# A change to a kernel

A Trainium2 kernel in raw Bass. Each change is traced through the code before it is run; then its result is given, and at the end why.

## The inputs

From the reference program:

~~~python
kernel_name = 'mk_gnn_preln_d4_gnn_r16_37f8c3'
~~~

The reference program's inputs, by name, type and shape:

~~~text
x: float32 [3125, 64]
src: int32 [103125]
dst: int32 [103125]
edge_attr_32: float32 [103125, 32]
edge_attr_64: float32 [103125, 64]
edge_weight: float32 [103125]
edge_weight_n2: float32 [103125]
L0_gnn_W: float32 [64, 64]
L0_gnn_b: float32 [64]
L0_gnn_deg_coeff: float32 [2]
L0_gnn_coeff_param: float32 [3]
L0_gnn_scale_param: float32 [1]
L1_gnn_We: float32 [32, 64]
L1_gnn_be: float32 [64]
L1_gnn_W1: float32 [64, 64]
L1_gnn_b1: float32 [64]
L1_gnn_W2: float32 [64, 64]
L1_gnn_b2: float32 [64]
L1_gnn_eps_gin: float32 []
L1_gnn_gamma: float32 [64]
L1_gnn_beta: float32 [64]
L2_gnn_node_ln_w: float32 [64]
L2_gnn_node_ln_b: float32 [64]
L2_gnn_node_W: float32 [32, 64]
L2_gnn_node_b: float32 [32]
L2_gnn_edge_ln_w: float32 [64]
L2_gnn_edge_ln_b: float32 [64]
L2_gnn_edge_W: float32 [32, 64]
L2_gnn_edge_b: float32 [32]
L2_gnn_red_ln_w: float32 [64]
L2_gnn_red_ln_b: float32 [64]
L2_gnn_red_W: float32 [64, 64]
L2_gnn_red_b: float32 [64]
L3_gnn_W_l: float32 [64, 384]
L3_gnn_W_r: float32 [64, 384]
L3_gnn_att: float32 [6, 64]
L3_gnn_bias: float32 [64]
~~~

## The kernel

This version passes the check below. Parts that the changes do not touch are left out, as marked.

~~~python
import numpy as np
from contextlib import ExitStack, contextmanager
import concourse.bass as bass
from concourse import mybir
F32 = mybir.dt.float32
I32 = mybir.dt.int32
F16 = mybir.dt.float16
BF16 = mybir.dt.bfloat16
ALU = mybir.AluOpType
ACT = mybir.ActivationFunctionType
AX = mybir.AxisListType.X
DVE = mybir.EngineType.DVE
SP = mybir.EngineType.SP
# ... lines 14 to 17 left out
B = 8
# ... lines 19 to 25 left out
TAKEN = GROUP - 1
# ... lines 27 to 30 left out
PB = 2 * B
# ... lines 32 to 47 left out
class Ctx:
# ... lines 49 to 56 left out
    def sem(self, name):
        self.used.append(self.nc.alloc_semaphore(self.phase + name))
        return self.used[-1]
    def sems(self, *names):
        return [self.sem(n) for n in names]
# ... lines 62 to 70 left out
    pass
class Chain:
    def __init__(self, engine, sem):
        self.engine, self.sem, self.count = engine, sem, 0
    def __call__(self, ins):
        self.count += 1
        ins.then_inc(self.sem, 1)
        self.engine.wait_ge(self.sem, self.count)
def pairs(engine, body):
    body(0, False)
    with engine.Fori(1, PAIRS - 1) as t:
        body(t, False)
    body(PAIRS - 1, True)
def by_parity(engine, body):
    for t in (0, 1, 2):
        body(t, t % 2, t // 2)
    with engine.Fori(1, PAIRS // 2 - 1) as u:
        body(2 * u + 1, 1, u)
        body(2 * u + 2, 0, u + 1)
    for t in (PAIRS - 2, PAIRS - 1):
        body(t, t % 2, t // 2)
def by_groups(engine, body):
    body(0)
    with engine.Fori(1, GROUPS // 2 - 1) as u:
        body(u)
    body(GROUPS // 2 - 1)
def live(n):
    return not isinstance(n, int) or n < USED
def batch_starts(nc, k, engine, n):
    return nc.values_load_multi_w_load_instructions(
        k.dst_i[0:1, bass.ds(n * B, B)], [engine], min_val=0, max_val=N,
        skip_runtime_bounds_check_because="dst is a node's number, 0 to N - 1, or N in the padding")[1]
def empty(last, h):
    return last and h >= USED - (BATCHES - 2)
def used_batch(t, h):
    return not empty(not more(t, 1), h)
def behind_one(t, q, m, h):
    return (t, 1, q, m) if h == 0 else (t + 1, 0, 1 - q, m + q)
def live_group(t, m, b):
    return not isinstance(t, int) or GROUP * (m + (b == TAKEN)) + TAKEN < USED
def rounds(b):
# ... lines 112 to 117 stand in the diff
    body(0, True, False)
    with engine.Fori(1, PAIRS - 1) as t:
        body(t, False, False)
    body(PAIRS - 1, False, True)
def wait_past(engine, sem, value):
    if not isinstance(value, int) or value > 0:
        engine.wait_ge(sem, value)
def over(ap, n):
    return ap.unsqueeze(2).to_broadcast([ap.shape[0], ap.shape[1], n])
def rows_over(ap, n):
    return ap.unsqueeze(1).to_broadcast([ap.shape[0], n, ap.shape[1]])
def tiles3(ap, a=B):
    return ap.rearrange("p (a b) -> p a b", a=a)
def setup(nc, k, ins):
    with Ctx(nc, "setup_") as c:
        loaded, chain_s, pool_s, act_s, z_ready, soft_ready, done, x_loaded = c.sems(
            "params_loaded", "dve_step", "pool_step", "act_step",
            "softplus_arg_ready", "softplus_parts_ready", "fold_in_psum", "x_loaded")
        zero_ready, zero_stored, run_ready, run_stored, blocks_ready = c.sems(
            "zeros_ready", "zeros_stored", "src_numbers_ready", "src_numbers_stored", "blocks_cleared")
        hT_ready, hTs_ready, wh_ready, wh_copied, nsq_ready, nrm_ready, table_stored, h_ready, ident_ready, folds_ready, cleared, rows_ready = c.sems(
            "hT_in_psum", "hT_ready", "wh_in_psum", "wh_copied", "norm_square_ready", "norm_ready", "table_stored",
            "h_ready", "ident_ready", "fold_factors_ready", "sums_cleared",
            "node_row_ready")
        nsq = c.sb("nsq", [P, NB])
        hT = c.sb("h_t", [D + 1, NPAD])
        ps = c.ps("node_ps", [P, 7 * 512])
        fold = c.ps("fold_ps", [P, 512])
        chunks = [range(b, min(NB, b + 4)) for b in range(0, NB, 4)]
        banks = [range(b, min(NB, b + 8)) for b in range(0, NB, 8)]
        wh_ps = tiles3(ps[:, 0:NB * D], NB)
        def cols(blocks):
            return slice(blocks[0] * P, (blocks[-1] + 1) * P)
        def rows(blocks):
            return slice(blocks[0], blocks[-1] + 1)
        zeros = c.sb("zeros", [H * B, P])
        w2 = c.sb("deg_v", [P, TILES])
        norm = Norm(c, k)
        run_i = c.sb("src_run_i", [P, TILES], I32)
        run_h = c.sb("src_run_h", [P, TILES], F16)
        half_h = c.sb("src_in_half", [P, TILES], F16)
        side_h = c.sb("src_side", [P, 2, TILES], F16)
        half_ready = c.sem("src_halves_ready")
# ... lines 161 to 167 left out
        loads = [
            (k.vectors[:, :], ins["vectors"].partition_broadcast(P)),
            (k.src_i[:, :], ins["src_t"]), (k.dst_i[:, :], ins["dst_t"]),
# ... lines 171 to 188 left out
        with nc.Block() as block:
# ... lines 190 to 280 left out
            def _(dve):
# ... lines 282 to 292 left out
                dve.sem_inc(ident_ready, 1)
# ... lines 294 to 332 left out
                dve.sem_inc(folds_ready, 1)
# ... lines 334 to 623 left out
def node3(nc, k):
    with Ctx(nc, "node3_") as c:
# ... lines 626 to 630 left out
        with nc.Block() as block:
# ... lines 632 to 643 left out
            def _(dve):
# ... lines 645 to 656 left out
                dve.sem_inc(h_ready, 1)
# ... lines 658 to 733 left out
class Gather:
    def __init__(self, c, k, table, slot, free, buffers=4):
        self.k, self.table, self.slot, self.free, self.buffers = k, table, slot, free, buffers
        self.idx = [c.sb(f"gather_idx{b}", [P, B], I32) for b in range(4)]
        self.gate = c.sem("pool_gate")
        self.idx_loaded = [c.sem(f"idx_loaded{b}") for b in range(4)]
        self.gathered = [c.sem(f"gathered{b}") for b in range(4)]
    def load(self, sp, t, h, q, m):
# ... lines 742 to 744 left out
        wait_past(sp, self.gathered[b], B * 16 * m)
        sp.dma_start(self.idx[b][:, :], self.k.src_t[:, bass.ds(t * 2 * B + h * B, B)]
                     ).then_inc(self.idx_loaded[b], 16)
    def gather(self, nc, pool, t, h, q, m, kept=None):
# ... lines 749 to 751 left out
        pool.wait_ge(self.idx_loaded[b], 16 * (m + 1))
# ... lines 753 to 755 left out
        pool.sem_inc(self.gate, 1)
        for j in range(B):
            nc.gpsimd.indirect_dma_start(
                self.slot(b, j), None, self.table[:, :],
                bass.IndirectOffsetOnAxis(ap=self.idx[b][:, j:j + 1], axis=0)).then_inc(self.gathered[b], 16)
    def first(self, nc, pool, h):
        pool.wait_ge(self.idx_loaded[h], 16)
        for j in range(B):
            nc.gpsimd.indirect_dma_start(
                self.slot(h, j), None, self.table[:, :],
                bass.IndirectOffsetOnAxis(ap=self.idx[h][:, j:j + 1], axis=0)).then_inc(self.gathered[h], 16)
    def loop(self, nc, pool, kept=None, begun=False):
        def body(t, q, m):
            if begun and isinstance(t, int) and t == 0:
                return
            for h in (0, 1):
                if used_batch(t, h):
                    self.gather(nc, pool, t, h, q, m, kept)
        by_parity(pool, body)
def window_starts(nc, k, engine, t, h):
    return nc.values_load_multi_w_load_instructions(
        k.dst_i[0:1, bass.ds(t * 2 * B + h * B, B)], [engine], min_val=0, max_val=N,
        skip_runtime_bounds_check_because="dst is a node's number, 0 to N - 1, or N in the padding")[1]
def onehot(dve, k, out, t, h, row):
    a = row.shape[1]
    own = k.dst_rel[:, bass.ds(t * 2 * B + h * B, B)].unsqueeze(2).unsqueeze(3)
    return dve.tensor_tensor(out.rearrange("p b (a w) -> p b a w", a=a), own.to_broadcast([P, B, a, P // a]),
                             row.unsqueeze(1).to_broadcast([P, B, a, P // a]), ALU.is_equal)
def sums_by_block(k, acc, half):
    at = slice(half * D, (half + 1) * D)
    to = k.sums_t[at, :].rearrange("p (b q) -> p q b", q=P)
    flat = acc[at, :, :].rearrange("p a b -> p (a b)")
    n, end = half * MID, (half + 1) * MID
    while n < end:
        q, b = divmod(n, NB)
        whole = (end - n) // NB if b == 0 else 0
        size = whole * NB if whole else min(NB - b, end - n)
        piece = flat[:, n - half * MID:n - half * MID + size]
        if whole:
            yield to[:, q:q + whole, :], size, piece.rearrange("p (q b) -> p q b", b=NB)
        else:
            yield to[:, q, b:b + size], size, piece
        n += size
def edge0(nc, k):
    BY_ACT = (3, 7, 11, 15)
    BY_DVE = tuple(j for j in range(PB) if j not in BY_ACT)
    NA, NV = len(BY_ACT), len(BY_DVE)
    RING_A, RING_V = 2, 8
    PARTS = ((0, 6), (6, 11), (11, PB))
    CHUNKS = [(o, min(512, MID - o)) for o in range(0, MID, 512)]
    with Ctx(nc, "edge0_") as c:
        idx = [c.sb(f"gather_idx{q}", [P, PB], I32) for q in (0, 1)]
        g = [c.sb(f"src_rows{q}", [P, PB, WH]) for q in (0, 1)]
        win = [c.sb(f"window{q}", [P, PB, WH]) for q in (0, 1)]
        drow = [c.sb(f"dst_row{h}", [P, ROWS], I32) for h in (0, 1)]
        oht = [c.sb(f"onehot_t{h}", [P, ROWS]) for h in (0, 1)]
        wcs = [c.sb(f"dst_rows{q}", [P, PB, WH]) for q in (0, 1)]
        col = [c.sb(f"src_col{q}", [P, PB]) for q in (0, 1)]
        mag = [c.sb(f"magnitude{q}", [P, PB]) for q in (0, 1)]
        neg = [c.sb(f"minus_magnitude{q}", [P, PB]) for q in (0, 1)]
        halves = [c.sb(f"halves{q}", [P, PB, 2, 2, D], F16) for q in (0, 1)]
        v = c.sb("weighted", [P, PB, 2, D])
        ring_v = [c.sb(f"onehot_src{r}", [P, MID], BF16) for r in range(RING_V)]
        ring_a = [c.sb(f"onehot_src_act{r}", [P, MID], BF16) for r in range(RING_A)]
        away = c.sb("distance", [P, MID], F16)
        prod = k.local[:, 0:PB, :]
        s = c.sb("small", [P, 12, PB])
        by_half = c.sb("scale_by_half", [P, PB, 2])
# ... lines 824 to 830 stand in the diff
         all_summed, copied) = c.sems(
            "onehot_t_ready", "dst_rows_in_psum", "dst_rows_read", "hi_ready", "lo_ready",
            "onehot_src_ready", "onehot_src_act_ready", "onehot_src_used", "onehot_src_act_used",
            "distance_done", "all_summed", "sums_copied")
        (prod_done, dot_done, norms_done, col_done, floor_done, recip_done, sim_done, pos_done, neg_done,
         signed_done, size_done, mag_done, minus_done, lift_done, scale_done, part_done, split_done, v_done) = c.sems(
            "prod_done", "dot_done", "norms_done", "col_done", "floor_done", "recip_done", "sim_done",
            "pos_done", "neg_done", "signed_done", "size_done", "mag_done", "minus_magnitude_done",
            "lift_done", "scale_done", "upper_half_done", "scale_split", "v_done")
        gate = c.sem("pool_gate")
        def parts_of(n):
            return wc_ps[:, 0:n * WH].rearrange("p (b d) -> p b d", d=WH)
        def slot_v(q, j):
            return ring_v[(NV * q + BY_DVE.index(j)) % RING_V]
        def slot_a(j):
            return ring_a[BY_ACT.index(j) % RING_A]
# ... lines 847 to 861 stand in the diff
                by_parity(sp, body)
            @block.gpsimd
            def _(pool):
                def body(t, q, m):
                    pool.wait_ge(idx_loaded[q], 16 * (m + 1))
                    wait_past(pool, prod_done, t - 1)
# ... lines 868 to 876 stand in the diff
                def expand(t, q, m, part):
                    a, b = PARTS[part]
                    pe.wait_ge(win_loaded[q], 16 * PB * (m + 1))
                    pe.wait_ge(oht_ready, 2 * t + 1 + (b > B))
                    wait_past(pe, wc_read, 3 * t + part)
                    out = parts_of(b - a)
                    for j in range(a, b):
                        mm = pe.matmul(out[:, j - a, :], oht[j // B][:, j % B * P:(j % B + 1) * P],
                                       win[q][:, j, :], start=True, stop=True)
                    mm.then_inc(wc_ready, 1)
                def add_up(t, q, j):
                    if j in BY_ACT:
                        a = BY_ACT.index(j)
                        pe.wait_ge(hot_a, NA * t + a + 1)
                        hot, used = slot_a(j), used_a
                    else:
                        pe.wait_ge(hot_v, NV * t + BY_DVE.index(j) + 1)
                        hot, used = slot_v(q, j), used_v
                    first = isinstance(t, int) and t == 0 and j == 0
                    for a in (0, 1):
                        for i, (o, w) in enumerate(CHUNKS):
                            mm = pe.matmul(acc[:, i, 0:w], halves[q][:, j, a, :, :].rearrange("p h d -> p (h d)"),
                                           hot[:, o:o + w], start=first and a == 0, stop=False)
                    mm.then_inc(used, 1)
                for t in (0, 1):
                    for part in range(3):
                        expand(t, t, 0, part)
                def body(t, q, m):
                    pe.wait_ge(lo_ready, t + 1)
                    for j in range(tiles_of(t)):
                        add_up(t, q, j)
                        if j in (1, 5, 9) and more(t, 2):
                            expand(t + 2, q, m + 1, j // 4)
                by_parity(pe, body)
                for i, (o, w) in enumerate(CHUNKS):
                    mm = pe.matmul(acc[:, i, 0:w], k.nothing[:, :], ring_v[0][:, o:o + w],
                                   start=False, stop=True)
                mm.then_inc(all_summed, 1)
            @block.scalar
            def _(act):
                def rows(t, q, part):
                    a, b = PARTS[part]
                    act.wait_ge(wc_ready, 3 * t + part + 1)
                    wait_past(act, v_done, t - 1)
                    act.activation(wcs[q][:, a:b, :], parts_of(b - a), ACT.Copy).then_inc(wc_read, 1)
                def one(t, q, a):
                    j = BY_ACT[a]
                    act.wait_ge(col_done, t + 1)
                    wait_past(act, hot_a, NA * t + a)
                    act.activation(away[:, :], k.node_row[:, :], ACT.Abs, bias=col[q][:, j:j + 1],
                                   scale=-1.0).then_inc(away_done, 1)
                    act.wait_ge(away_done, NA * t + a + 1)
                    act.wait_ge(minus_done, t + 1)
                    wait_past(act, used_a, NA * t + a + 1 - RING_A)
                    act.activation(slot_a(j)[:, :], away[:, :], ACT.Relu, bias=mag[q][:, j:j + 1],
                                   scale=neg[q][:, j:j + 1]).then_inc(hot_a, 1)
                for t in (0, 1):
                    for part in range(3):
                        rows(t, t, part)
                one(0, 0, 0)
                def body(t, q, m):
                    for a in (1, 2, 3):
                        if more(t, 2):
                            rows(t + 2, q, a - 1)
                        if BY_ACT[a] < tiles_of(t):
                            one(t, q, a)
                    if more(t, 1):
                        one(t + 1, 1 - q, 0)
                by_parity(act, body)
                act.wait_ge(all_summed, 1)
                for rows, n, cols in sums_by_block(k, acc, 0):
                    last = act.activation(rows, cols, ACT.Copy)
                last.then_inc(copied, 1)
            @block.vector
            def _(dve):
                def spread(t, h):
                    dve.wait_ge(rows_loaded[h], 16 * (t + 1))
                    wait_past(dve, wc_ready, 3 * t - 1 + h)
                    dve.tensor_tensor(tiles3(oht[h][:, :]), tiles3(drow[h][:, :]),
                                      over(k.win_node[:, bass.ds(t * PB + h * B, B)], P),
                                      ALU.is_equal).then_inc(oht_ready, 1)
                def one(t, q, j):
                    if j >= tiles_of(t):
                        return
                    wait_past(dve, used_v, NV * t + BY_DVE.index(j) + 1 - RING_V)
# ... lines 962 to 968 stand in the diff
                def dots(t, q):
                    dve.wait_ge(prod_done, t + 1)
                    dve.tensor_reduce(s[:, 0, :], prod, AX, ALU.add).then_inc(dot_done, 1)
                def both_norms(t, q):
                    dve.tensor_tensor(s[:, 1, :], g[q][:, :, D], wcs[q][:, :, D], ALU.mult).then_inc(norms_done, 1)
                    wait_past(dve, hot_v, NV * (t - 1))
                    wait_past(dve, hot_a, NA * (t - 1))
                    src = k.src_f[:, bass.ds(t * PB, PB)]
                    dve.tensor_scalar(s[:, 11, :], src, 0.0, float(MID), ALU.is_ge, ALU.mult).then_inc(part_done, 1)
                    dve.wait_ge(part_done, t + 1)
                    dve.scalar_tensor_tensor(col[q][:, :], src, float(QUARTER), s[:, 11, :], ALU.add,
                                             ALU.subtract).then_inc(col_done, 1)
                def floored(t):
                    dve.wait_ge(norms_done, t + 1)
                    dve.tensor_scalar(s[:, 2, :], s[:, 1, :], 1e-8, None, ALU.max).then_inc(floor_done, 1)
                def inverted(t):
                    dve.wait_ge(floor_done, t + 1)
                    dve.reciprocal(s[:, 3, :], s[:, 2, :]).then_inc(recip_done, 1)
                def similarity(t):
                    dve.wait_ge(recip_done, t + 1)
                    dve.wait_ge(dot_done, t + 1)
                    dve.tensor_tensor(s[:, 4, :], s[:, 0, :], s[:, 3, :], ALU.mult).then_inc(sim_done, 1)
                def by_sign(t):
                    cols = bass.ds(t * PB, PB)
                    dve.wait_ge(sim_done, t + 1)
                    dve.scalar_tensor_tensor(s[:, 5, :], s[:, 4, :], 0.0, k.w_pos[:, cols], ALU.max,
                                             ALU.mult).then_inc(pos_done, 1)
                    dve.scalar_tensor_tensor(s[:, 6, :], s[:, 4, :], 0.0, k.w_neg[:, cols], ALU.min,
                                             ALU.mult).then_inc(neg_done, 1)
                def signed(t):
                    dve.wait_ge(pos_done, t + 1)
                    dve.wait_ge(neg_done, t + 1)
                    dve.tensor_tensor(s[:, 7, :], s[:, 5, :], s[:, 6, :], ALU.add).then_inc(signed_done, 1)
                def sized(t, q):
                    dve.wait_ge(signed_done, t + 1)
                    dve.tensor_tensor(s[:, 8, :], s[:, 7, :], wcs[q][:, :, D], ALU.mult).then_inc(size_done, 1)
                def power(t, q):
                    dve.wait_ge(size_done, t + 1)
                    dve.tensor_scalar(mag[q][:, :].bitcast(I32), s[:, 8, :].bitcast(I32), EXPONENT, LEAST,
                                      ALU.bitwise_and, ALU.bitwise_or).then_inc(mag_done, 1)
                def minus(t, q):
# ... lines 1010 to 1018 left out
                def split(t):
                    src = k.src_f[:, bass.ds(t * PB, PB)]
# ... lines 1021 to 1024 left out
                def weighted(t, q):
                    dve.wait_ge(split_done, t + 1)
                    dve.tensor_tensor(v[:, :, :, :], wcs[q][:, :, 0:D].unsqueeze(2).to_broadcast([P, PB, 2, D]),
                                      by_half[:, :, :].unsqueeze(3).to_broadcast([P, PB, 2, D]),
                                      ALU.mult).then_inc(v_done, 1)
                def high(t, q):
                    dve.wait_ge(v_done, t + 1)
                    wait_past(dve, used_v, NV * (t - 1))
# ... lines 1033 to 1059 left out
                def body(t, q, m):
                    n, o = t + 1, 1 - q
                    one(t, q, 0)
                    if more(t, 2):
                        spread(t + 2, 0)
                    one(t, q, 1)
                    if more(t, 1):
                        products(n, o, m + q)
                    one(t, q, 2)
                    if more(t, 1):
                        dots(n, o)
                    one(t, q, 4)
                    if more(t, 1):
                        both_norms(n, o)
                    one(t, q, 5)
                    if more(t, 2):
                        spread(t + 2, 1)
                    if more(t, 1):
                        floored(n)
                    one(t, q, 6)
                    if more(t, 1):
                        inverted(n)
                    one(t, q, 8)
                    if more(t, 1):
                        similarity(n)
                    one(t, q, 9)
                    if more(t, 1):
                        by_sign(n)
                    one(t, q, 10)
                    if more(t, 1):
                        signed(n)
                    one(t, q, 12)
                    if more(t, 1):
# ... lines 1093 to 1095 left out
                    if more(t, 1):
# ... lines 1097 to 1101 left out
                    if more(t, 1):
# ... lines 1103 to 1126 left out
    for i, (before, behind) in enumerate([(k.before, k.behind), (k.kept_before, k.kept_behind)]):
# ... lines 1128 to 1141 left out
def edge1(nc, k):
    RING = 13
    PART = [(NB * p // GROUP, NB * (p + 1) // GROUP) for p in range(GROUP)]
    with Ctx(nc, "edge1_") as c:
        idx = [c.sb(f"gather_idx{p}", [P, B], I32) for p in range(TAKEN)]
# ... lines 1147 to 1154 left out
        high_ready = c.sem("high_halves_ready")
# ... lines 1156 to 1159 left out
        row_ready = c.sem("columns_in_psum")
# ... lines 1161 to 1170 left out
        idx_loaded = [c.sem(f"idx_loaded{p}") for p in range(TAKEN)]
        gathered = [c.sem(f"gathered{p}") for p in range(TAKEN)]
        ea_loaded = [c.sem(f"edge_attr_loaded{p}") for p in range(GROUP)]
        srcb_loaded = [c.sem(f"src_loaded{v}") for v in (0, 1)]
        added = [c.sem(f"added{j}") for j in range(B)]
        (oh_ready, m_ready, msg_ready, sums_ready, hot_ready, hot_used, rowsT_ready, prepared,
         gate) = c.sems(
            "onehot_ready", "msg_in_psum", "msg_ready", "sums_in_psum", "onehot_src_ready",
            "onehot_src_used", "src_rows_t_ready", "buffers_prepared", "pool_gate")
        with nc.Block() as block:
            @block.sync
            def _(sp):
                def numbers(gi, v):
                    wait_past(sp, hot_ready, NB * (gi - 1))
                    sp.dma_start(srcb[v][:, :], k.t_src[bass.ds(GROUP * gi + TAKEN, 1), :].to_broadcast([P, ROWS])
                                 ).then_inc(srcb_loaded[v], 16)
                def body(u):
                    for v in (0, 1):
                        gi = 2 * u + v
                        for p in range(TAKEN):
                            if not live(GROUP * gi + p):
                                continue
                            wait_past(sp, gathered[p], 16 * B * gi)
                            sp.dma_start(idx[p][:, :], k.src_t[:, bass.ds((GROUP * gi + p) * B, B)]
                                         ).then_inc(idx_loaded[p], 16)
                        if live(GROUP * gi + GROUP + TAKEN):
                            numbers(gi + 1, 1 - v)
                        for p in range(GROUP):
                            n = GROUP * gi + p
                            if live(n):
                                wait_past(sp, m_ready, n - TAKEN)
                                sp.dma_start(ea[p][:, :], k.ea32[bass.ds(n, 1)].rearrange("a f e -> (a f) e")
                                             ).then_inc(ea_loaded[p], 16)
                numbers(0, 0)
                by_groups(sp, body)
            @block.gpsimd
            def _(pool):
                def body(u):
                    for v in (0, 1):
                        gi = 2 * u + v
                        for p in range(TAKEN):
                            if not live(GROUP * gi + p):
                                continue
                            pool.wait_ge(idx_loaded[p], 16 * (gi + 1))
                            wait_past(pool, m_ready, GROUP * gi + p - TAKEN)
                            pool.sem_inc(gate, 1)
                            for j in range(B):
                                nc.gpsimd.indirect_dma_start(
                                    g[p][:, j, :], None, k.t_h[:, :],
                                    bass.IndirectOffsetOnAxis(ap=idx[p][:, j:j + 1], axis=0)
                                    ).then_inc(gathered[p], 16)
                by_groups(pool, body)
            @block.tensor
            def _(pe):
# ... lines 1225 to 1233 left out
                def messages(gi, v, p):
# ... lines 1235 to 1237 left out
                    if p < TAKEN:
                        pe.wait_ge(gathered[p], 16 * B * (gi + 1))
# ... lines 1240 to 1270 left out
                def body(u):
                    for v in (0, 1):
                        gi = 2 * u + v
                        for p in range(GROUP):
                            b0, b1 = PART[p]
                            one = (gi, v, p + 1) if p < TAKEN else (gi + 1, 1 - v, 0)
                            two = (gi, v, p + 2) if p + 2 < GROUP else (gi + 1, 1 - v, p + 2 - GROUP)
                            ahead = live(GROUP * gi + GROUP + TAKEN)
                            if ahead and p:
                                select(gi + 1, b0, b0 + 2)
                            if live(GROUP * gi + p + 1):
                                sums(*one)
                            if ahead and p:
                                select(gi + 1, b0 + 2, b0 + 4)
                            if live(GROUP * gi + p + 2):
                                messages(*two)
                            if ahead:
                                select(gi + 1, b0 + 4 if p else b0, b1)
# ... lines 1289 to 1310 left out
                def body(u):
                    for v in (0, 1):
                        gi = 2 * u + v
                        for p in range(GROUP):
                            two = (gi, v, p + 2) if p + 2 < GROUP else (gi + 1, 1 - v, p + 2 - GROUP)
                            if live(GROUP * gi + p + 2):
                                relu(*two)
                        if live(GROUP * gi + GROUP + TAKEN):
                            take(gi + 1)
                by_groups(act, body)
            @block.vector
            def _(dve):
# ... lines 1323 to 1328 left out
                def onehot_of(n, h):
                    dve.tensor_tensor(oh[h][:, :, :], over(k.dst_rel[:, bass.ds(n * B, B)], P),
                                      row[:, :, :].to_broadcast([P, B, P]), ALU.is_equal).then_inc(oh_ready, 1)
                def add(n, h, j, base):
# ... lines 1333 to 1337 left out
                    acc = k.acc_both[half, bass.ds(base, P)]
# ... lines 1339 to 1352 left out
                def body(u):
                    for v in (0, 1):
                        gi = 2 * u + v
                        for p in range(GROUP):
                            n, h = GROUP * gi + p, p % 2
                            b0, b1 = PART[p]
                            ahead = live(GROUP * gi + GROUP + TAKEN)
                            if not live(n):
                                continue
                            dve.wait_ge(sums_ready, n + 1)
                            if live(n + 2):
                                onehot_of(n + 2, h)
                            for j, base in enumerate(batch_starts(nc, k, DVE, n)):
                                add(n, h, j, base)
                                if ahead and b0 + j < b1:
                                    hot(gi + 1, 1 - v, u + v, b0 + j)
                by_groups(dve, body)
def edge2(nc, k, cat, ga, catTp_ready):
    with Ctx(nc, "edge2_") as c:
# ... lines 1372 to 1384 left out
        ea_ready = [c.sem(f"edge_attr_loaded{b}") for b in range(4)]
# ... lines 1386 to 1391 left out
        added = [c.sem(f"added{j}") for j in range(B)]
        row_ready = c.sem("columns_in_psum")
# ... lines 1394 to 1412 left out
        with nc.Block() as block:
            @block.sync
            def _(sp):
                def numbers(sp, m):
                    wait_past(sp, hot_ready, HALVED * m)
                    sp.dma_start(half[:, :], k.t_half[bass.ds(GROUP * m + TAKEN, 1), :].to_broadcast([P, ROWS])
                                 ).then_inc(half_loaded, 16)
                def sides(m):
                    wait_past(sp, taken, 2 * m)
                    for i in (0, 1):
                        sp.dma_start(side[i * D:(i + 1) * D, :],
                                     k.t_side[i][bass.ds(GROUP * m + TAKEN, 1), :].to_broadcast([D, ROWS])
# ... lines 1425 to 1427 left out
                numbers(sp, 0)
                for h in (0, 1):
                    ga.load(sp, 1, h, 1, 0)
                def body(t, q, m):
                    for h in (0, 1):
                        if not used_batch(t, h):
                            continue
                        if used_batch(t, h + 1) and not (isinstance(t, int) and 2 * t + h + 1 < 4):
                            tt, hh, qq, mm = behind_one(t, q, m, h)
                            ga.load(sp, tt, hh, qq, mm)
                        b = 2 * q + h
                        wait_past(sp, hep_ready, 2 * t + h - 3)
                        sp.dma_start(ea[b][:, :, :].rearrange("p i e -> p (i e)"), k.ea64[bass.ds(2 * t + h, 1)].rearrange("a f e -> (a f) e")
                                     ).then_inc(ea_ready[b], 16)
                        if b == 2 and not (isinstance(t, int) and t == 1):
                            numbers(sp, m)
                        if b == TAKEN:
                            sides(m)
# ... lines 1446 to 1450 left out
            def _(pe):
# ... lines 1452 to 1483 left out
                pe.sem_inc(catTp_ready, 2)
# ... lines 1485 to 1490 left out
                def body(t, q, m):
                    first = isinstance(t, int) and t == 0
                    for h in (0, 1):
# ... lines 1494 to 1499 left out
                        else:
                            pe.wait_ge(ga.gathered[b], B * 16 * (m + 1))
# ... lines 1502 to 1552 left out
                def body(t, first, last):
                    for h in (0, 1):
                        if empty(last, h):
                            continue
                        n = 2 * t + h + 1
                        act.wait_ge(catTp_ready, n + 2)
                        act.activation(catT[:, :, :], catTp[:, :, :], ACT.Copy).then_inc(catT_ready, 1)
                        if not empty(last, h + 1):
                            act.wait_ge(hep_ready, n + 1)
                            root(hep[:, :, HALF:HALF + D], 0, n + 1, sq1, std1_ready)
                        act.wait_ge(rp_ready, n)
                        root(rp[:, :, D:2 * D], 1, n, sq2, std2_ready)
                ends_apart(act, body)
            @block.vector
            def _(dve):
                dve.sem_inc(added[B - 2], 1)
                dve.sem_inc(added[B - 1], 2)
# ... lines 1570 to 1639 left out
                def add(n, h, t, m=0, hots=range(0)):
                    dve.wait_ge(sums_ready, n)
                    for j, base in enumerate(window_starts(nc, k, DVE, t, h)):
                        dve.wait_ge(added[j - 2], n if j != 1 else n + 1)
                        acc = k.acc[j % 2][0:D + 1, bass.ds(base, P)]
# ... lines 1645 to 1682 left out
def edge3a(nc, k):
    with Ctx(nc, "edge3a_") as c:
# ... lines 1685 to 1696 left out
        rows_ready = [c.sem(f"rows_loaded{h}") for h in (0, 1)]
        win_ready = [c.sem(f"window_loaded{h}") for h in (0, 1)]
        kept = [c.sem(f"rows_kept{b}") for b in range(4)]
        stored = [c.sem(f"scores_stored{h}") for h in (0, 1)]
# ... lines 1701 to 1703 left out
        nums_ready = c.sem("window_nodes_in_psum")
        fetched = c.sem("early_scores_fetched")
        ga = Gather(c, k, k.t_h3, lambda b, j: g[b][:, j, :], hcTp_ready)
        with nc.Block() as block:
            @block.sync
            def _(sp):
                def load(t, h):
# ... lines 1711 to 1713 left out
                    sp.dma_start(drow[h][:, :], k.dst_row[bass.ds(2 * t + h, 1), :].to_broadcast([P, ROWS])
                                 ).then_inc(rows_ready[h], 16)
                    for j, base in enumerate(window_starts(nc, k, SP, t, h)):
                        sp.dma_start(win[h][:, j, :], k.t_h3[bass.ds(base, P), :]
# ... lines 1718 to 1723 left out
                def body(t, q, m):
                    for h in (0, 1):
                        if not used_batch(t, h):
                            continue
                        b = 2 * q + h
                        sp.wait_ge(ga.gathered[b], B * 16 * (m + 1))
                        if more(t, 2):
                            ga.load(sp, t + 2, h, q, m + 1)
                        sp.dma_start(k.kept[bass.ds(2 * t + h, 1)].rearrange("a p (b d) -> (a p) b d", b=B),
                                     g[b][:, :, :]).then_inc(kept[b], 16)
                        if more(t, 1):
                            load(t + 1, h)
# ... lines 1736 to 1759 left out
                sp.wait_ge(ga.idx_loaded[1], 16 * (rounds(1) + 1))
# ... lines 1761 to 1766 left out
            def _(pe):
                pe.sem_inc(hcTp_ready, 2)
                pe.sem_inc(z_ready, 8)
                pe.sem_inc(scTp_ready, 2)
                def turn(n, h, tt, q, m):
# ... lines 1772 to 1775 left out
                    pe.wait_ge(ga.gathered[b], B * 16 * (m + 1))
# ... lines 1777 to 1794 left out
                def body(t, q, m):
                    first = isinstance(t, int) and t == 0
                    for h in (0, 1):
                        if not used_batch(t, h):
                            continue
                        n = 2 * t + h + 1
                        pe.wait_ge(hcT_ready, n + 1)
                        project(n, h, 0)
                        project(n, h, 1)
                        if used_batch(t, h + 1):
                            tt, hh, qq, mm = behind_one(t, q, m, h)
                            turn(n + 1, hh, tt + 1, qq, mm)
                        if not (first and h == 0):
                            turn_scores(n - 1, 1 - h)
                        project(n, h, 2)
                        project(n, h, 3)
# ... lines 1811 to 1813 left out
            def _(act):
                act.sem_inc(hcT_ready, 1)
                act.sem_inc(scT_ready, 1)
# ... lines 1817 to 1820 left out
                def store(n, h, at, tt):
# ... lines 1822 to 1825 left out
                    act.dma_start(k.scores_d[:, bass.ds(at, 1)].rearrange("h a b e -> h (a b) e"),
                                  scT[h][:, :]).then_inc(stored[h], 16)
                turned(1, 0)
                def body(t, first, last):
                    for h in (0, 1):
                        if empty(last, h):
                            continue
                        n = 2 * t + h + 1
                        if not empty(last, h + 1):
                            turned(n + 1, 1 - h)
                        if not (first and h == 0):
                            store(n - 1, 1 - h, 2 * t + h - 1, t - 1 + h)
# ... lines 1838 to 1846 left out
            def _(dve):
                dve.sem_inc(oht_ready, 2)
                dve.sem_inc(terms_ready, 2)
                dve.sem_inc(summed, 4)
                def nodes(n, h, t):
                    dve.wait_ge(oht_ready, n)
                    dve.tensor_copy(nums[:, h, :], k.win_node[:, bass.ds(t * 2 * B + h * B, B)]
# ... lines 1854 to 1878 left out
                def body(t, last):
                    for h in (0, 1):
                        if empty(last, h):
                            continue
                        n = 2 * t + h + 1
                        weigh(n, 0)
                        if not last:
                            nodes(n + 2, h, t + 1)
                        weigh(n, 1)
                        sum_terms(n, h, 0)
                        if not last:
                            onehot_t(n + 2, h, t + 1)
                        weigh(n, 2)
                        weigh(n, 3)
                        sum_terms(n, h, 1)
# ... lines 1894 to 2045 left out
def edge3b(nc, k):
    POOL_T, ACT_T = range(0, 5), range(5, 8)
    with Ctx(nc, "edge3b_") as c:
# ... lines 2049 to 2056 left out
        row_ready = c.sem("columns_in_psum")
        raw_ready = [c.sem(f"alpha_loaded{h}") for h in (0, 1)]
        st_ready = [c.sem(f"rows_loaded{h}") for h in (0, 1)]
# ... lines 2060 to 2062 left out
        summed = [c.sem(f"sums_in_psum{j}") for j in range(B)]
        added = [c.sem(f"added{j}") for j in range(B)]
# ... lines 2065 to 2070 left out
        with nc.Block() as block:
            @block.sync
            def _(sp):
                def body(t, last):
                    for h in (0, 1):
                        if empty(last, h):
                            continue
                        n = 2 * t + h + 1
                        at = bass.ds(2 * t + h, 1)
                        sp.wait_ge(alp_ready, n)
                        sp.dma_start(raw[h][:, :], k.scores_d[:, at].rearrange("h a b e -> h (a b) e")
                                     ).then_inc(raw_ready[h], 16)
                        for used in (hp_pool, hp_act):
                            sp.wait_ge(used, n)
                        sp.dma_start(st[h][:, :, :], k.kept[at].rearrange("a p (b d) -> (a p) b d", b=B)
                                     ).then_inc(st_ready[h], 16)
                pairs(sp, body)
            @block.gpsimd
            def _(pool):
                pool.sem_inc(hp_pool, 2)
                def body(t, last):
                    for h in (0, 1):
                        if empty(last, h):
                            continue
                        n = 2 * t + h + 1
                        pool.wait_ge(st_ready[h], 16 * (t + 1))
                        pool.wait_ge(summed[B - 1], n)
                        pool.wait_ge(al_ready, n)
                        weigh(nc.gpsimd, h, POOL_T).then_inc(hp_pool, 1)
                pairs(pool, body)
            @block.scalar
            def _(act):
                act.sem_inc(hp_act, 2)
                def body(t, last):
                    for h in (0, 1):
                        if empty(last, h):
                            continue
                        n = 2 * t + h + 1
                        act.wait_ge(st_ready[h], 16 * (t + 1))
                        act.wait_ge(summed[B - 1], n)
                        act.wait_ge(al_ready, n)
                        for j in ACT_T:
                            for a in range(H):
                                w = act.activation(hp[h][:, j, a, :], st[h][:, j, :], ACT.Copy,
                                                   scale=al[h][:, a, j:j + 1])
                        w.then_inc(hp_act, 1)
                pairs(act, body)
            @block.tensor
            def _(pe):
                pe.sem_inc(alp_ready, 2)
                pe.sem_inc(summed[B - 1], 2)
# ... lines 2122 to 2126 left out
                def body(t, last):
                    for h in (0, 1):
                        if empty(last, h):
                            continue
                        n = 2 * t + h + 1
                        if not empty(last, h + 1):
                            alphas(1 - h, t + 1 + h)
                        pe.wait_ge(oh_ready, n)
                        pe.wait_ge(hp_pool, n + 2)
                        for j in range(B):
                            if j == ACT_T[0]:
                                pe.wait_ge(hp_act, n + 2)
                            o = (j + 4) % B
                            pe.wait_ge(added[o], n + starts[o] - (j < 4))
                            for i in range(HP):
                                mm = pe.matmul(sums[j % 4][:, i, :],
                                               hp[h][:, j, 2 * i:2 * i + 2, :].rearrange("p a d -> p (a d)"),
                                               oh[h][:, j, :], start=True, stop=True)
                            mm.then_inc(summed[j], 1)
                pairs(pe, body)
            @block.vector
            def _(dve):
                for j in range(B):
                    if starts[j]:
                        dve.sem_inc(added[j], starts[j])
# ... lines 2152 to 2163 left out
                def body(t, last):
                    for h in (0, 1):
                        if empty(last, h):
                            continue
                        n = 2 * t + h + 1
                        if not empty(last, h + 1):
                            prepare(n + 1, 1 - h, t + h)
                        for j, base in enumerate(window_starts(nc, k, DVE, t, h)):
                            dve.wait_ge(summed[j], n + 2 if j == B - 1 else n)
                            dve.wait_ge(added[j - 2], n + starts[j - 2] - (j < 2))
                            acc = acc3[j % 2][:, :, bass.ds(base, P)]
                            dve.tensor_tensor(acc, acc, sums[j % 4][:, :, :], ALU.add).then_inc(added[j], 1)
                pairs(dve, body)
def build(nc, ins, out):
# ... lines 2178 to 2189 left out
    k.src_t, k.dst_row, k.ea32, k.ea64, k.dst_seq = (
        ins["src_t"], ins["dst_row"], ins["ea32"], ins["ea64"], ins["dst_seq"])
    with Ctx(nc) as c:
# ... lines 2193 to 2216 left out
        (k.deg_coeff, k.coeff, k.scale, k.eps_gin, k.be, k.eb, k.gamma, k.beta, k.rb, k.bias3, k.att_row) = (
            k.vectors[:, sum(widths[:i]):sum(widths[:i + 1])] for i in range(len(widths)))
# ... lines 2219 to 2257 left out
        with Ctx(nc, "layers_") as layers:
# ... lines 2259 to 2269 left out
            with Ctx(nc, "table2_") as shared:
                cat = [shared.sb(f"cat{b}", [P, B // 2, 2, D]) for b in range(4)]
                turned = shared.sem("cat_t_in_psum")
# ... lines 2273 to 2282 left out
def kernel(x, src, dst, edge_attr_32, edge_attr_64, edge_weight, edge_weight_n2, L0_gnn_W, L0_gnn_b,
# ... lines 2284 to 2315 left out
    arrays = {
        "x": padded(x, NPAD),
        "src_t": by_tile(src), "dst_t": by_tile(dst, N),
# ... lines 2319 to 2343 left out
~~~

## The check

Each version is built for the chip and then run in the instruction-level simulator with its race detector on. The run must end, and the outputs must be finite and agree with the reference within bounds. A version can fail by a data race, a semaphore race, a deadlock, NaN or inf, wrong values, a read of memory that it has not written, or a refusal by the build. The simulator fills memory that was never written with NaN and refuses most reads of bytes that still belong to an earlier tile.

## Change 1, to the kernel above

~~~diff
--- before.py
+++ after.py
@@ -112,6 +112,8 @@
     return (USED - b + 3) // 4
 def tiles_of(t):
     return min(2 * B, -(-E // P) - t * 2 * B) if isinstance(t, int) else 2 * B
+def half_of(t, h):
+    return max(0, min(B, tiles_of(t) - h * B))
 def more(t, ahead):
     return not isinstance(t, int) or t + ahead < PAIRS
 def ends_apart(engine, body):
@@ -824,7 +826,7 @@
         wc_ps = c.ps("dst_rows_ps", [P, 512])
         acc = c.ps("sums_ps", [P, 4, 512])
         idx_loaded = [c.sem(f"idx_loaded{q}") for q in (0, 1)]
-        gathered = [c.sem(f"gathered{q}") for q in (0, 1)]
+        gathered = [[c.sem(f"gathered{q}_half{h}") for h in (0, 1)] for q in (0, 1)]
         rows_loaded = [c.sem(f"rows_loaded{h}") for h in (0, 1)]
         win_loaded = [c.sem(f"window_loaded{q}") for q in (0, 1)]
         (oht_ready, wc_ready, wc_read, hi_ready, lo_ready, hot_v, hot_a, used_v, used_a, away_done,
@@ -847,15 +849,21 @@
         with nc.Block() as block:
             @block.sync
             def _(sp):
+                def numbers(t, q, m):
+                    for h in (0, 1):
+                        wait_past(sp, gathered[q][h], 16 * B * m)
+                    sp.dma_start(idx[q][:, :], k.src_t[:, bass.ds(t * PB, PB)]).then_inc(idx_loaded[q], 16)
+                numbers(0, 0, 0)
                 def body(t, q, m):
-                    wait_past(sp, gathered[q], 16 * PB * m)
-                    sp.dma_start(idx[q][:, :], k.src_t[:, bass.ds(t * PB, PB)]).then_inc(idx_loaded[q], 16)
+                    if more(t, 1):
+                        numbers(t + 1, 1 - q, m + q)
                     for h in (0, 1):
                         wait_past(sp, oht_ready, 2 * t + h - 1)
                         sp.dma_start(drow[h][:, :], k.dst_row[bass.ds(2 * t + h, 1), :].to_broadcast([P, ROWS])
                                      ).then_inc(rows_loaded[h], 16)
                     wait_past(sp, wc_ready, 3 * t - 3)
                     for h in (0, 1):
+                        sp.wait_ge(gathered[q][h], 16 * (B * m + half_of(t, h)))
                         for j, base in enumerate(window_starts(nc, k, SP, t, h)):
                             sp.dma_start(win[q][:, h * B + j, :], k.t_wh[bass.ds(base, P), :]
                                          ).then_inc(win_loaded[q], 16)
@@ -868,9 +876,12 @@
                     wait_past(pool, norms_done, t - 1)
                     pool.sem_inc(gate, 1)
                     for j in range(tiles_of(t)):
+                        if j % B == 0:
+                            wait_past(pool, used_v, NV * (t - 3) + 5 * j // B + 1)
+                            pool.sem_inc(gate, 1)
                         nc.gpsimd.indirect_dma_start(
                             g[q][:, j, :], None, k.t_wh[:, :],
-                            bass.IndirectOffsetOnAxis(ap=idx[q][:, j:j + 1], axis=0)).then_inc(gathered[q], 16)
+                            bass.IndirectOffsetOnAxis(ap=idx[q][:, j:j + 1], axis=0)).then_inc(gathered[q][j // B], 16)
                 by_parity(pool, body)
             @block.tensor
             def _(pe):
@@ -962,7 +973,8 @@
                     dve.tensor_scalar(slot_v(q, j)[:, :], k.node_row[:, :], col[q][:, j:j + 1],
                                       mag[q][:, j:j + 1], ALU.is_equal, ALU.mult).then_inc(hot_v, 1)
                 def products(t, q, m):
-                    dve.wait_ge(gathered[q], 16 * (PB * m + tiles_of(t)))
+                    for h in (0, 1):
+                        dve.wait_ge(gathered[q][h], 16 * (B * m + half_of(t, h)))
                     dve.wait_ge(wc_read, 3 * t + 3)
                     dve.tensor_tensor(prod, g[q][:, :, 0:D], wcs[q][:, :, 0:D],
                                       ALU.mult).then_inc(prod_done, 1)
~~~

### Trace

1. The diff, hunk by hunk.
 - `half_of(t, h)` is a new helper: the number of tiles in half h of pair t, from 0 to 8.
 - `gathered` goes from two semaphores to four, `gathered[q][h]`.
 - SP: `numbers(t, q, m)` loads `idx[q]`. `numbers(0, 0, 0)` runs first, then body t loads the numbers of pair t + 1. Before the loads into `win[q]`, half h waits on `gathered[q][h]`.
 - Pool: at j = 0 and j = 8 there is a wait on `used_v` and a `sem_inc(gate, 1)`. Gather j increments `gathered[q][j // B]`.
 - DVE: `products` waits on both halves in place of the one count.

2. Which trips does `by_parity` make? It runs 0, 1, 2, then 2u+1 and 2u+2 for u from 1 to PAIRS // 2 - 2 (`pairs` shows that Fori's end is excluded), then PAIRS - 2 and PAIRS - 1. Without repeats this needs PAIRS odd: with 9 the loop gives 3, 4, 5, 6 and the tail 7, 8. The helper existed before and is unchanged. In every trip q = t % 2 and m = t // 2, symbolic trips included: (2u+1, 1, u) and (2u+2, 0, u+1).

3. Are the arguments of the look-ahead right? `numbers(t + 1, 1 - q, m + q)`: t = 0 gives (1, 1, 0), t = 1 gives (2, 0, 1), t = 2 gives (3, 1, 1). The symbolic 2u+1 gives (2u+2, 0, u+1), and 2u+2 gives (2u+3, 1, u+1). The last body has `more(t, 1)` false, so each pair is loaded exactly once. Pool's `idx_loaded[q] >= 16 * (m + 1)` therefore still counts the right load.

4. Can `idx` be overwritten while a gather reads it? `numbers(t + 1)` overwrites what the gathers of pair t - 1 read. It waits for both halves at `16 * B * m`: for pair 2, 128 on each of `gathered[0][0]` and `gathered[0][1]`, which is all 16 gathers of pair 0. A full 16 per DMA is what the Trainium skill's DMA page requires for completion. No gather on that buffer can add to the count meanwhile, since the next ones need `idx_loaded` from this very load. The count is thus unambiguous, and the write is ordered.

5. Are the split counts exact for `products`? Pair t has `B * m` earlier gathers in each half, if all earlier pairs on the buffer are full; only the last pair can be short. For t = 3, m = 1, the waits are 16 * (8 + 8) = 256 on each half. For a last pair of 5 tiles, half 0 waits for 16 * (8m + 5) and half 1 for 16 * 8m, which earlier pairs have met. The gathers j = 0..4 all go to half 0. Sums match the former `16 * (PB * m + tiles_of(t))`.
 Could pair t + 2 meet the wait of pair t early? Pool's `wait_past(pool, prod_done, t - 1)` at pair t + 2 asks for t + 1, hence `products(t)` already ran. SP's wait is earlier still, because products(t) needs `wc_read`, which needs the windows of t. That order excludes a mixed count.

6. The Pool wait, in numbers: `NV * (t - 3) + 5 * j // B + 1`, NV = 12. Python reads `5 * j // B` as (5j) // 8: 0 at j = 0 and 5 at j = 8. So t = 2 gives -11 and -6, skipped; t = 3 gives 1 and 6; t = 4 gives 13 and 18. The targets are the first and sixth DVE tile of pair t - 3, j = 0 and j = 6. Pair t - 3 is always full, so the increments exist. In the symbolic loop t begins at 3, and the value is at least 1.

7. Does this wait with the new SP wait form a cycle? Gather 3, half 1, needs PE past `add_up(0, .., 6)`. Before that tile PE does `expand(2, .., 0)` after j = 1 and part 1 after j = 5. These need the windows of pair 2, which now need the gathers of pair 2. Those need only idx 2 (after gathers 0), prod_done 1 and norms_done 1, which are pair 0's, while their `used_v` wait is skipped. None of it depends on gather 3.
 In general: gather t needs PE in pair t - 3 at j = 6. PE there needs win t - 1, so gather t - 1, so PE in pair t - 4 at j = 6, which is earlier on PE's queue. The dependency steps down by one each time.

8. DVE and SP on that path. DVE reaches `one(t - 3, q, 6)` after `products(t - 2)`, needing gather t - 2, and after `spread(t - 1, 1)`, needing the drow load of SP body t - 1. SP body t - 1 first runs `numbers(t)`, waiting for gathers t - 2, which its preceding body already awaited. Its drow loads come before the wait on gathers t - 1. So no block on gather t stands ahead of what gather t needs.
 ACT's `rows(t - 1, q, ..)` waits for `v_done` t - 2, which is pair t - 3. The DVE lines that fix when that runs are partly left out; they are unchanged, and no new edge enters there.

9. The start. PE's prologue runs expand(0) and expand(1). Windows 0 wait for 128 on both halves of q = 0; gather 0 waits only for idx 0, loaded before body 0. Windows 1 wait for gather 1, whose idx is loaded in SP body 0 ahead of windows 0, and whose prod_done target is 0. Gather 1 thus needs nothing from DVE. The DVE prologue of pair 0 needs windows 0 and gather 0. SP's drow loads for t = 1 need `oht_ready` 1 and 2, from pair 0's spreads. Both progress.

10. The end. Gather PAIRS - 1 waits on pair PAIRS - 4, whose tiles PE finishes before needing the last windows. If the last pair has at most 8 tiles, j = 8 never comes and half 1 has no gathers; SP's zero-tile wait is already met.

11. `g` and `win` protection: Pool keeps `prod_done` and `norms_done` at t - 1 before overwriting `g[q]`. SP keeps `wc_ready >= 3t - 3` before overwriting `win[q]`. The diff removes no wait other than the ones it replaces. `gate` is only incremented in the printed lines, and `used_v` comes from PE alone, in its matmul order.

12. Legality: no new buffer appears. Two semaphores are added under distinct names; the semaphore total cannot be formed from printed lines. The operands of the gathers and loads are unchanged, and the new expressions are of the forms already used (`NV * (t - 1)`, `16 * (m + 1)`).

13. Weighing: the riskiest new access is the early overwrite of `idx[1 - q]`, closed by `wait_past(sp, gathered[q][h], 16 * B * m)` on both halves. The riskiest new dependency is Pool's `used_v` wait, closed by its reach of three pairs back against PE's two pairs ahead. What remains is the semaphore or register budget, which is not visible. The forecast is a pass.

Verdict before the run: it passes the check (chance of passing: 85 in 100).

### Result

The version passed the check. It also gave the right result on a Trainium2 chip.

## Why change 1 passed

A near version failed with a semaphore race:

~~~text
SemaphoreRace: SP (I-427) waits for semaphore $102 edge0_gathered0 >= 128, which can be met by Pool (I-1383) (incremented it to 16), Pool (I-1386) (incremented it to 32), Pool (I-1389) (incremented it to 48), Pool (I-1392) (incremented it to 64), Pool (I-1395) (incremented it to 80), Pool (I-1398) (incremented it to 96), Pool (I-1401) (incremented it to 112), Pool (I-1404) (incremented it to 128) and also by Pool (I-1408) (incremented it to 144), Pool (I-1411) (incremented it to 160), Pool (I-1414) (incremented it to 176), Pool (I-1417) (incremented it to 192), Pool (I-1420) (incremented it to 208), Pool (I-1423) (incremented it to 224), Pool (I-1426) (incremented it to 240), Pool (I-1429) ( [cut]
~~~

From that version to this one (the hunks that bear on the fault; 2 others are left out):

~~~diff
--- before.py
+++ after.py
@@ -113,4 +113,6 @@
 def tiles_of(t):
     return min(2 * B, -(-E // P) - t * 2 * B) if isinstance(t, int) else 2 * B
+def half_of(t, h):
+    return max(0, min(B, tiles_of(t) - h * B))
 def more(t, ahead):
     return not isinstance(t, int) or t + ahead < PAIRS
@@ -825,5 +827,5 @@
         acc = c.ps("sums_ps", [P, 4, 512])
         idx_loaded = [c.sem(f"idx_loaded{q}") for q in (0, 1)]
-        gathered = [c.sem(f"gathered{q}") for q in (0, 1)]
+        gathered = [[c.sem(f"gathered{q}_half{h}") for h in (0, 1)] for q in (0, 1)]
         rows_loaded = [c.sem(f"rows_loaded{h}") for h in (0, 1)]
         win_loaded = [c.sem(f"window_loaded{q}") for q in (0, 1)]
@@ -861,5 +864,5 @@
                     wait_past(sp, wc_ready, 3 * t - 3)
                     for h in (0, 1):
-                        sp.wait_ge(gathered[q], 16 * (PB * m + min((h + 1) * B, tiles_of(t))))
+                        sp.wait_ge(gathered[q][h], 16 * (B * m + half_of(t, h)))
                         for j, base in enumerate(window_starts(nc, k, SP, t, h)):
                             sp.dma_start(win[q][:, h * B + j, :], k.t_wh[bass.ds(base, P), :]
@@ -879,5 +882,5 @@
                         nc.gpsimd.indirect_dma_start(
                             g[q][:, j, :], None, k.t_wh[:, :],
-                            bass.IndirectOffsetOnAxis(ap=idx[q][:, j:j + 1], axis=0)).then_inc(gathered[q], 16)
+                            bass.IndirectOffsetOnAxis(ap=idx[q][:, j:j + 1], axis=0)).then_inc(gathered[q][j // B], 16)
                 by_parity(pool, body)
             @block.tensor
~~~

The most fragile place is SP's wait for half a pair's gathers before it loads `win[q]`. In the near version all 16 gathers of a pair incremented one `gathered[q]`, and SP waited for a count in the middle: 16 * min(8, 16) = 128 for half 0. The message shows eight Pool increments reaching 128 (I-1383 to I-1404). It lists the gathers after them, 144 and up, as increments that could meet the same wait.

The Trainium skill's DMA page gives the rule behind it: DMAs in flight on one semaphore finish their parts independently, so an intermediate value does not tell which bytes have landed. The count 128 could be filled partly by gathers of half 1.

Here `.then_inc(gathered[q][j // B], 16)` gives each half its own semaphore, and `sp.wait_ge(gathered[q][h], 16 * (B * m + half_of(t, h)))` asks for everything issued on it so far. Pair t + 2 adds to it only after `wait_past(pool, prod_done, t - 1)`, with its own t put in, sees `products(t)`. Those need `wc_read`, hence the windows SP loads after its wait. No later increment can stand in for a missing one.

The trace in hindsight. The forecast was right. Step 5 decided it: it recounted the split targets (256 on each half for t = 3) and excluded gathers of pair t + 2 from meeting the wait of pair t. It did not say why the split is needed inside one pair, where a half count on a shared semaphore can be met by the other half's gathers. Step 8 rested partly on left-out DVE lines for `v_done`, and step 12 left the semaphore total open. The pass settles both for the build and this simulated run, and the correct result on the chip was a separate run.

To carry over. When a wait is moved to part of a batch of DMAs on one semaphore, check whether the rest of the batch can fill the count. A wait on DMAs that no wait or drain orders among themselves is pinned only if its target is the sum of all their increments that can have been issued by then.
